# A change to a kernel

A Trainium2 kernel in raw Bass. Each change is traced through the code before it is run; then its result is given, and at the end why.

## The inputs

From the reference program:

~~~python
kernel_name = 'mk_adj_resnorm_d1_adj_r2_74aac1'
_drawn_inputs = setup_inputs
def setup_inputs(seed: int=0):
    np.random.seed(seed)
    _w = jnp.asarray
    def _rec_inputs():
        import jax
        import jax.numpy as jnp
        _gk = jax.random.key(seed)
        x = -9.806e-05 + 1 * jax.random.normal(jax.random.fold_in(_gk, 1), (8192, 128), jnp.float32)
        _w = (1.0 + jnp.arange(8192, dtype=jnp.float32)) ** (-0.5)
        _w = _w / _w.mean()
        _pij = jnp.clip(0.000244141 * _w[:, None] * _w[None, :], 0.0, 1.0)
        _a = jax.random.uniform(jax.random.fold_in(_gk, 2), (8192, 8192)) < _pij
        _a = jnp.logical_or(_a, jnp.eye(8192, dtype=bool))
        _af = _a.astype(jnp.float32)
        _af = _af * jax.random.uniform(jax.random.fold_in(_gk, 3), (8192, 8192), jnp.float32, 0.05, 1)
        adj = _af
        return (x, adj)
    x, adj = _rec_inputs()
    def _L0_gnn_setup():
        import jax, jax.numpy as jnp
        import numpy as np
        def _lap_mul(A, x):
            d = 1.0 / jnp.sqrt(jnp.sum(A, axis=-1))
            return d[:, None] * (A @ (d[:, None] * x))
        key = jax.random.key(seed)
        k1, k2, k3, k4, k5, k6 = jax.random.split(key, 6)
        N, D_IN, D_OUT = (2048, 128, 128)
        x = jax.random.normal(k1, (N, D_IN), dtype=jnp.float32)
        A = jax.random.uniform(k2, (N, N), dtype=jnp.float32)
        s1 = 1.0 / np.sqrt(D_IN)
        W1 = jax.random.uniform(k3, (D_IN, D_OUT), minval=-s1, maxval=s1, dtype=jnp.float32)
        b1 = jax.random.uniform(k4, (D_OUT,), minval=-s1, maxval=s1, dtype=jnp.float32)
        W2 = jax.random.uniform(k5, (D_IN, D_OUT), minval=-s1, maxval=s1, dtype=jnp.float32)
        b2 = jax.random.uniform(k6, (D_OUT,), minval=-s1, maxval=s1, dtype=jnp.float32)
        return {'x': x, 'A': A, 'W1': W1, 'b1': b1, 'W2': W2, 'b2': b2, 'sigma': 1, 'k': 4}
    _L0_gnn_all = _L0_gnn_setup()
    _L0_gnn_in = {k: v for k, v in _L0_gnn_all.items() if k in ('W1', 'b1', 'W2', 'b2')}
    del _L0_gnn_all
    return {'x': x, 'adj': adj, 'L0_gnn_W1': _L0_gnn_in['W1'], 'L0_gnn_b1': _L0_gnn_in['b1'], 'L0_gnn_W2': _L0_gnn_in['W2'], 'L0_gnn_b2': _L0_gnn_in['b2']}
def setup_inputs(seed=0):
    import zlib
    import numpy as np
    out = dict(_drawn_inputs(seed))
    spreads = {}
    factors = {}
    for name, (base, spread) in spreads.items():
        noise = np.random.default_rng([zlib.crc32(name.encode()), seed]).standard_normal(out[name].shape)
        drawn = base * np.exp(spread * noise) if base else spread * noise
        out[name] = jnp.asarray(drawn.astype(out[name].dtype))
    for name, factor in factors.items():
        out[name] = (out[name] * factor).astype(out[name].dtype)
    return out
~~~

## The kernel

This version passes the check below. Parts that the changes do not touch are left out, as marked.

~~~python
import concourse.bass as bass
from concourse import mybir
from contextlib import ExitStack
def resnorm_graph_kernel(nc, x_in, adj_in, w1_in, b1_in, w2_in, b2_in, out):
    fp32 = mybir.dt.float32
    bf16 = mybir.dt.bfloat16
    u32 = mybir.dt.uint32
    fp32r = mybir.dt.float32r
    ALU = mybir.AluOpType
    ACT = mybir.ActivationFunctionType
    X = mybir.AxisListType.X
    ds = bass.ds
    P = 128
    N = P * (x_in.shape[1] // P)
    BLOCKS = N // P
    SB = adj_in.shape[2] // 4
    SUPERS = N // SB
    PER = SB // P
    HALF = PER // 2
    HCOLS = HALF * SB
    BANK = 512
# ... lines 22 to 28 stand in the diff
    PIECES = 8
    PERIOD = 2 * SUPERS
    EARLY = BLOCKS // (2 * SUPERS)
    LATE = SUPERS - EARLY
    SLOTS = 7
    def tri(i):
        return i * (i + 1) // 2
    LOW = tri(SUPERS)
    HIGH = LOW - SUPERS
    TILES1 = SUPERS * SUPERS
# ... lines 39 to 50 stand in the diff
        return (k - 1) * k + j * 2 + h
    def high_column(k, j):
        gg = j + down(k) + 1
        return gg if isinstance(gg, int) else gg.with_bounds(min_val=0, max_val=SUPERS - 1)
    def numbered(m):
        return m, m - 1, m * 2
    def down(k):
        return k * -1 + (SUPERS - 1) if not isinstance(k, int) else SUPERS - 1 - k
    d_row = nc.dram_tensor("d_row", (BLOCKS, P), fp32).ap()
    sq_rows = nc.dram_tensor("sq_rows", (3, BLOCKS, P), bf16).ap()
    y2_rows = nc.dram_tensor("y2_rows", (N, F), fp32).ap()
    ctx = ExitStack()
    with ctx:
        def sb(name, shape, dt=fp32):
            return ctx.enter_context(nc.sbuf_tensor(name, shape, dt))
        def sem(name):
            return ctx.enter_context(nc.semaphore(name))
        base = (nc.sbuf_base + 31) // 32 * 32
        WORD, ROWS = 4, N * 4
        sb("arena", [P, 6 * N + 4 * HALF * F])
        def at(name, offset, shape, dt=fp32):
            return nc.alloc_sbuf_tensor_at(name, shape, dt, offset=base + offset)
        A, B, C, D, E = (i * ROWS for i in range(5))
        y1 = at("y1", A, [P, N])
        conv1_t = at("conv1_t", B, [P, N])
        ring = at("ring", C + 4 * SB * WORD, [P, SLOTS * HCOLS])
        lower_ring = at("lower_ring", C + 4 * SB * WORD, [P, 2 * HCOLS], fp32r)
# ... lines 78 to 84 stand in the diff
        z_l = at("z_l", D, [P, N], fp32r)
        quarters = at("quarters", E, [P, HALF, SB])
        lower_quarters = at("lower_quarters", E, [P, HALF, SB], fp32r)
        y2_now = at("y2_now", E + HCOLS * WORD, [P, 2, HALF * F])
        y2_l = at("y2_l", E + HCOLS * WORD, [P, 2, HALF * F], fp32r)
        x_y2 = at("x_y2", E + (HCOLS + SB) * WORD, [P, SB])
        neg_half_sq = at("neg_half_sq", E + (HCOLS + 2 * SB) * WORD, [P, N // 4], bf16)
        z_stage_h = at("z_stage_h", E + (HCOLS + 3 * SB) * WORD, [P, 2, P], fp32r)
        z_stage_l = at("z_stage_l", E + (HCOLS + 3 * SB + 2 * P) * WORD, [P, 2, P], fp32r)
        conv2_t = at("conv2_t", E + ROWS, [P, N])
# ... lines 95 to 98 left out
        late_ring = at("late_ring", C, [P, 2 * 2 * HCOLS])
        y2_h = at("y2_h", 6 * ROWS, [P, 2, HALF * F], fp32r)
        upper_pieces = [at("upper_piece0", 6 * ROWS + SB * WORD, [P, BANK], fp32r),
                        at("upper_piece1", 6 * ROWS + (SB + BANK) * WORD, [P, BANK], fp32r),
                        at("upper_piece2", E + (HCOLS + 3 * SB + 4 * P) * WORD, [P, BANK], fp32r),
                        sb("upper_piece3", [P, BANK], fp32r)]
        y_stage = at("y_stage", 6 * ROWS + SB * WORD, [P, 2, HALF * F])
        y_stage_h = at("y_stage_h", 6 * ROWS + SB * WORD, [P, 2, HALF * F], fp32r)
        def ring_slot(tile, h, start=0, size=HCOLS):
            return ring[:, ds((tile * 2 + h) % SLOTS * HCOLS + start, size)]
        def whole_slot(v):
            return whole_ring[:, ds(v % 3 * HCOLS, HCOLS)]
        def upper_slot(v, start=0, size=HCOLS):
            return upper_ring[:, ds(v % 2 * HCOLS + start, size)]
        def lower_slot(v, start=0, size=HCOLS):
            return lower_ring[:, ds(v % 2 * HCOLS + start, size)]
        x_res = [y_stage[:, :, :].rearrange("p h n -> p (h n)"), x_y2[:, :]]
        y_stage_l = at("y_stage_l", 6 * ROWS, [P, 2, HALF * F], fp32r)
        rows_t = at("rows_t", 6 * ROWS, [BLOCKS, 3, P])
        rows_bf = at("rows_bf", 6 * ROWS + 3 * P * WORD, [BLOCKS, 3, P], bf16)
        ident = sb("ident", [P, P])
        ones = sb("ones", [P, 1])
# ... lines 121 to 138 left out
        prod_ps = ctx.enter_context(nc.psum_tensor("prod_ps", [P, 2 * SB], fp32))
        score_ps = ctx.enter_context(nc.psum_tensor("score_ps", [P, 2 * SB], fp32))
        sums_ps = score_ps[:, 0:PER]
        z_ps = score_ps[:, SB:2 * SB]
        rows_ps = score_ps[0:BLOCKS, BANK:BANK + P]
        turned_ps = score_ps[:, 0:SB]
        dense_ps = score_ps[:, SB:2 * SB]
        s_const = sem("const_landed")
        s_x = sem("x_landed")
        s_memset = sem("constants_set")
        s_zeroed = sem("conv_zeroed")
        s_tile = [sem("tile_half0_landed"), sem("tile_half1_landed")]
        s_prod_half = sem("product_halves_done")
        s_staged = sem("y_halves_staged")
        s_added = sem("products_added")
        s_upper = sem("upper_halves_ready")
# ... lines 155 to 162 stand in the diff
        s_d = sem("d_steps")
        s_y1 = sem("y1_supers_ready")
        s_dall = sem("d1_transposed")
        s_drows = sem("d_rows_copied")
        s_dstored = sem("d_row_stored")
        s_dbc = sem("d_broadcast_landed")
        s_lap = sem("lap_ready")
        s_zps = sem("z_in_psum")
        s_prez = sem("pre_z_ready")
        s_z = sem("z_supers_ready")
# ... lines 173 to 215 left out
        b2_row = b2_in.rearrange("(a f) -> a f", a=1)
        block = ctx.enter_context(nc.Block())
        @block.sync
        def _(sp):
            sp.dma_start(y1[:, :], x_in).then_inc(s_x, 16)
            def load_half(tile, ii, gg, h, to, free):
                for s, v in free:
                    sp.wait_ge(s, v)
                if not (isinstance(tile, int) and tile == 0):
                    sp.wait_ge(s_tile[h], tile * 16)
# ... lines 226 to 248 stand in the diff
            load_high(1, 0)
            load_high(2, 0)
            load_high(2, 1)
            with sp.Fori(3, SUPERS) as k:
                with sp.Fori(0, k) as j:
                    load_high(k, j)
            sp.wait_ge(s_split, 5)
            sp.dma_start(sq_rows.rearrange("r b p -> b r p"), rows_bf[:, :, :]).then_inc(s_sqst, 16)
            sp.wait_ge(s_sqst, 16)
            sp.wait_ge(s_prod_half, 2 * PROD2)
            sq_flat = sq_rows.rearrange("r (q g b) p -> g r q (b p)", g=4, b=BANK // P)
            for g in range(4):
                sp.dma_start(neg_half_sq[32 * g:32 * g + 3, :].rearrange("r (q c) -> r q c", c=BANK),
# ... lines 262 to 271 left out
            def load_y2(gg, h):
                sp.dma_start(y2_now[:, h, :].rearrange("p (b f) -> p b f", f=F),
                             y2_view[ds(gg, 1), :, h * HALF:(h + 1) * HALF, :].rearrange("a p b f -> p (a b) f")
                             ).then_inc(s_y2now[h], 16)
            def load_quarters(w, gg, h):
                for b in range(HALF):
                    if not (isinstance(w, int) and w == 0):
                        sp.wait_ge(s_piece, w * PIECES + 2 * b - 6)
                    half = (w - gg * PERIOD) * SUPERS - h * (SUPERS - 1) + gg * 2
                    if not isinstance(half, int):
                        half = half.with_bounds(min_val=0, max_val=2 * TILES1 - 1)
# ... lines 283 to 321 left out
            def late_half(m, ii, gg, h, slot_no):
                load_half(m + TILE_LATE, ii, gg, h, late_ring[:, ds(slot_no * (2 * HCOLS) + h * HCOLS, HCOLS)],
                          [(s_prod_half, m * 2 - 3 + h - 2 * BEHIND)])
# ... lines 325 to 356 left out
            sp.wait_ge(s_out, 16 * SUPERS)
        @block.gpsimd
        def _(pool):
            pool.dma_start(w1[:, :], w1_in).then_inc(s_const, 16)
            pool.dma_start(w2[:, :], w2_in).then_inc(s_const, 16)
            pool.dma_start(b1[:, :], b1_in.rearrange("(f a) -> f a", a=1)).then_inc(s_const, 16)
            pool.dma_start(b2[:, :], b2_row.to_broadcast([P, F])).then_inc(s_const, 16)
            nc.gpsimd.memset(ident[:, :], 0.0).then_inc(s_memset, 1)
            pool.wait_ge(s_memset, 1)
            nc.gpsimd.affine_select(out=ident[:, :], in_=ident[:, :], compare_op=ALU.not_equal, fill=1.0, base=0,
# ... lines 367 to 384 stand in the diff
            d_flat = d_row.rearrange("(s b) p -> s (b p)", b=PER)
            def load_d(k):
                if not (isinstance(k, int) and k == 0):
                    pool.wait_ge(s_lap, k)
# ... lines 389 to 395 stand in the diff
            load_d(0)
            lower_y(1, 0)
            load_d(1)
            for j in range(2):
                lower_y(2, j)
            load_d(2)
            with pool.Fori(3, SUPERS) as k:
                for j in range(2):
                    lower_y(k, j)
                load_d(k)
                with pool.Fori(2, k) as j:
                    lower_y(k, j)
            pool.wait_ge(s_prod_half, 2 * PROD2)
            nc.gpsimd.memset(conv2_t[:, :], 0.0).then_inc(s_zeroed, 1)
            def lower_pieces(w):
                for i in range(PIECES):
                    b, at_c = i // 2, ds(i % 2 * BANK, BANK)
# ... lines 413 to 430 left out
                lower_pieces(w)
            pool.wait_ge(s_kept, 2 * BLOCKS)
            pool.wait_ge(s_y2st, 16 * SUPERS)
            for g in range(SUPERS):
                if g >= 2:
                    pool.wait_ge(s_nsum, g - 1)
                for j in range(PER * K):
                    nc.gpsimd.indirect_dma_start(
                        gathered[g % 2][:, j * F:(j + 1) * F], None, y2_rows,
                        bass.IndirectOffsetOnAxis(ap=near[:, g * PER + j // K, j % K:j % K + 1], axis=0)
# ... lines 441 to 463 stand in the diff
            def square(k):
                act.wait_ge(s_z, k + 1)
                nc.scalar.activation(z_sq[:, :], conv1_t[:, ds(down(k) * SB, SB)], ACT.Square).then_inc(s_zsq, 1)
            def upper_y(k, j, h):
                act.wait_ge(s_prod_half, high_half(k, j, h) + (2 * LOW - 1))
                nc.scalar.copy(y_stage_h[:, h, :], y1[:, ds(high_column(k, j) * (PER * F) + h * (HALF * F), HALF * F)]
                               ).then_inc(s_staged, 1)
            def upper_tile_half(k, j, h):
                v = high_half(k, j, h)
                if isinstance(v, int) and v < 2:
                    act.wait_ge(s_prod_half, v + (2 * LOW - 3))
                else:
                    act.wait_ge(s_upper_used, v - 1)
                    act.wait_ge(s_lower, v - 1)
                act.wait_ge(s_tile[h], high_product(k, j)[0] * 16 + (TILE_OF * 16 + 16))
                nc.scalar.copy(upper_slot(v), whole_slot(v)).then_inc(s_upper, 1)
            def upper_parts(k, j, after):
# ... lines 481 to 483 left out
                if after is not None:
                    upper_tile_half(after[0], after[1], 0)
            def upper_z(c):
                nc.scalar.copy(z_h[:, c * SB:(c + 1) * SB], conv1_t[:, c * SB:(c + 1) * SB]).then_inc(s_zh, 1)
# ... lines 488 to 509 left out
            act.wait_ge(s_prod_half, 2 * PROD2)
# ... lines 511 to 517 left out
            def upper_piece(w, i):
                if i % 2 == 0:
                    act.wait_ge(s_quarter[i // 2], w * 16 + 16)
                if not (isinstance(w, int) and w * PIECES + i < 4):
                    act.wait_ge(s_piece, w * PIECES + i - 3)
                nc.scalar.copy(upper_pieces[i % 4][:, :], quarters[:, i // 2, i % 2 * BANK:(i % 2 + 1) * BANK]
                               ).then_inc(s_upiece, 1)
            def upper_y2(gg, h):
                act.wait_ge(s_y2now[h], gg * 16 + 16)
                nc.scalar.copy(y2_h[:, h, :], y2_now[:, h, :]).then_inc(s_y2h, 1)
            def stage_z(t, p):
                nc.scalar.copy(z_stage_h[:, p, :], z_h[:, ds(t * P, P)].bitcast(fp32))
                nc.scalar.copy(z_stage_l[:, p, :], z_l[:, ds(t * P, P)].bitcast(fp32)).then_inc(s_zst, 1)
            def search(t, p, first=False, w=None, y2=None, last=False):
                if not first:
                    act.wait_ge(s_at, t - 1)
                for c in range(PER):
                    act.wait_ge(s_chunk, t * PER + c + 1)
                    nc.scalar.copy(scores[p][:, c * SB:(c + 1) * SB],
# ... lines 537 to 539 left out
                    if w is not None and not (last and c >= PIECES - 2):
                        upper_piece(w + (c + 2) // PIECES, (c + 2) % PIECES)
                    if y2 is not None and c == PIECES // 2:
# ... lines 543 to 554 left out
            act.wait_ge(s_prod_half, 2 * PROD2)
# ... lines 556 to 577 left out
                    if g == 0:
                        searches(start + 6)
                        searches(start + 8)
                searches(n * PERIOD + PERIOD - 2, y2=(n + 1, 0))
                search(n * PERIOD + (PERIOD + LAG), 0, w=n * PERIOD + PERIOD, y2=(n + 1, 1))
                search(n * PERIOD + (PERIOD + LAG + 1), 1, w=n * PERIOD + (PERIOD + 1))
            searches(2 * BEHIND - 2, last=True)
            similarities(SUPERS - 1)
            with act.Fori(0, SUPERS) as g:
                act.wait_ge(s_norm, g * 8 + 7)
# ... lines 588 to 602 stand in the diff
                dve.wait_ge(s_added, m)
                nc.vector.tensor_tensor(target[:, ds(at, SB)], target[:, ds(at, SB)],
                                        prod_ps[:, ds((m % 2) * SB, SB)], ALU.add).then_inc(s_added, 1)
            def finish_rows(ii):
                dve.wait_ge(s_sums, ii + 1)
                nc.vector.tensor_copy(small[:, 0, :], sums_ps).then_inc(s_sums_c, 1)
                nc.vector.tensor_copy(row_sum[:, ds(ii * PER, PER)], sums_ps)
                dve.wait_ge(s_root, ii + 1)
                nc.vector.reciprocal(small[:, 2, :], small[:, 1, :]).then_inc(s_d, 1)
                dve.wait_ge(s_d, ii * 2 + 1)
                nc.vector.tensor_copy(d1[:, ds(ii * PER, PER)], small[:, 2, :]).then_inc(s_d, 1)
# ... lines 614 to 658 stand in the diff
                if not (isinstance(k, int) and k == 0):
                    dve.wait_ge(s_zps, k)
                nc.vector.tensor_tensor(lap_t[:, :], conv1_t[:, ds(down(k) * SB, SB)], d_bcast[:, :],
                                        ALU.mult).then_inc(s_lap, 1)
            def leaky(k):
                dve.wait_ge(s_prez, k + 1)
                nc.vector.scalar_tensor_tensor(conv1_t[:, ds(down(k) * SB, SB)], pre_z[:, :], 0.1, pre_z[:, :],
                                               ALU.mult, ALU.max).then_inc(s_z, 1)
            def copy_sq(k):
                dve.wait_ge(s_sqps, k + 1)
                nc.vector.tensor_copy(sq[:, ds(down(k) * PER, PER)], sums_ps).then_inc(s_sq, 1)
            def lower_tile_parts(k, j):
                for h in range(2):
                    v = high_half(k, j, h)
                    dve.wait_ge(s_upper, v + 1)
                    dve.wait_ge(s_prod_half, v + (2 * LOW - 1))
                    nc.vector.tensor_tensor(lower_slot(v), whole_slot(v), upper_slot(v).bitcast(fp32),
                                            ALU.subtract).then_inc(s_lower, 1)
            lower_tile_parts(1, 0)
            lap(0, LOW)
            leaky(0)
            lower_tile_parts(2, 0)
            add_product(high_product(1, 0), conv1_t, down(1) * SB)
            lap(1, high_product(2, 0)[0])
            lower_tile_parts(2, 1)
            add_product(high_product(2, 0), conv1_t, down(2) * SB)
            leaky(1)
            copy_sq(0)
            with dve.Fori(3, SUPERS) as k:
                lower_tile_parts(k, 0)
                add_product(high_product(k - 1, k - 2), conv1_t, down(k - 1) * SB)
# ... lines 690 to 692 left out
                add_product(high_product(k, 0), conv1_t, down(k) * SB)
                leaky(k - 1)
                with dve.Fori(2, k) as j:
                    lower_tile_parts(k, j)
                    add_product(high_product(k, j - 1), conv1_t, down(k) * SB)
            add_product(high_product(last, last - 1), conv1_t, 0)
            copy_sq(last - 1)
            lap(last, PROD2)
            def lower_z(count, c):
                dve.wait_ge(s_zh, count + 1)
                nc.vector.tensor_tensor(z_l[:, c * SB:(c + 1) * SB], conv1_t[:, c * SB:(c + 1) * SB],
                                        z_h[:, c * SB:(c + 1) * SB].bitcast(fp32), ALU.subtract).then_inc(s_zl, 1)
            split_order = [*range(SPLIT_FIRST, SUPERS), *range(SPLIT_FIRST)]
            for count in range(2):
                lower_z(count, split_order[count])
            leaky(last)
            for count in range(2, 4):
                lower_z(count, split_order[count])
# ... lines 711 to 723 left out
            for count in range(4, SUPERS):
                lower_z(count, split_order[count])
            def search(t, p):
                dve.wait_ge(s_evac, t * PER + PER)
                nc.vector.tensor_copy(gate[:, 0:1], ones[:, :])
# ... lines 729 to 736 left out
            def follow(pair, late=False):
                u = pair - LAG // 2
                m, before, _ = numbered(u + PROD2)
                if late:
                    dve.wait_ge(s_prod_half, m * 2 + (2 - 2 * BEHIND))
                else:
                    dve.wait_ge(s_piece, u * (2 * PIECES) + 2 * PIECES)
                dve.wait_ge(s_added, m)
                target = conv2_t[:, ds((u % SUPERS) * SB, SB)]
                nc.vector.tensor_tensor(target, target, prod_ps[:, ds((m % 2) * SB, SB)], ALU.add
                                        ).then_inc(s_added, 1)
            def new_degrees(g, kept):
                at = ds(g * PER, PER)
                dve.wait_ge(s_kept, kept)
                nc.vector.scalar_tensor_tensor(dist[:, 0], best[:, at, :], -2.0,
                                               sq[:, at].unsqueeze(2).to_broadcast([P, PER, K]),
                                               ALU.mult, ALU.add).then_inc(s_dist, 1)
                dve.wait_ge(s_dist, g * 2 + 1)
                nc.vector.tensor_scalar(dist[:, 0], dist[:, 0], 0.0, EPS_DIST, ALU.max, ALU.add).then_inc(s_dist, 1)
                dve.wait_ge(s_exp, g * 2 + 2)
                nc.vector.tensor_reduce(small[:, 3, :], dist[:, 1], X, ALU.add).then_inc(s_deg, 1)
                nc.vector.tensor_copy(sim[:, at, :], dist[:, 1])
                dve.wait_ge(s_deg, g * 4 + 1)
                nc.vector.tensor_tensor(small[:, 0, :], small[:, 3, :], row_sum[:, at], ALU.add).then_inc(s_deg, 1)
# ... lines 761 to 769 left out
                with dve.Fori(first, PER // 2 - 1) as q:
                    for p in range(2):
                        search(g * PER + q * 2 + 2 + p, p)
                    if with_products:
                        follow(g * (PER // 2) + q + 1)
                search(g * PER + PER, 0)
                new_degrees(g, (g * PER + PER + 1) * 2)
                search(g * PER + PER + 1, 1)
                if with_products:
                    follow(g * (PER // 2) + PER // 2)
# ... lines 780 to 786 stand in the diff
            with dve.Fori(2, SUPERS - 1) as g:
                segment(g, True)
            with dve.Fori((BLOCKS - PER) // 2 + 1, BLOCKS // 2) as pair:
                search(pair * 2, 0)
                search(pair * 2 + 1, 1)
                follow(pair)
            new_degrees(SUPERS - 1, 2 * BLOCKS)
            with dve.Fori(BLOCKS // 2, EARLY * SUPERS + LAG // 2) as pair:
                follow(pair, True)
            def late_sums(g, q, p):
# ... lines 797 to 805 left out
                if not (isinstance(g, int) and g == 0):
                    dve.wait_ge(s_turn, g)
                nc.vector.tensor_reduce(near_sum[:, :].rearrange("p (b f) -> p b f", f=F),
                                        rows.rearrange("p b k f -> p b f k"), X, ALU.add).then_inc(s_nsum, 1)
            def totals(g):
                dve.wait_ge(s_prod_half, g * (2 * LATE) + 2 * (PROD2 + EARLY * SUPERS + LATE - BEHIND))
                nc.vector.tensor_tensor(conv2_t[:, ds(g * SB, SB)], conv2_t[:, ds(g * SB, SB)],
                                        prod_ps[:, ds((g % 2) * SB, SB)], ALU.add).then_inc(s_added, 1)
                dve.wait_ge(s_added, g + (PROD2 + EARLY * SUPERS + 1))
                dve.wait_ge(s_turn, g + 1)
                if not (isinstance(g, int) and g == 0):
                    dve.wait_ge(s_dense, g)
                nc.vector.tensor_tensor(total_t[:, :], turned_ps, conv2_t[:, ds(g * SB, SB)],
                                        ALU.add).then_inc(s_tot, 1)
            def finish(g, q, p):
# ... lines 821 to 830 left out
                nc.vector.tensor_tensor(x3, x3, b2[:, :].unsqueeze(1).to_broadcast([P, PER, F]), ALU.add
# ... lines 832 to 834 left out
                if not (isinstance(g, int) and g == 0):
# ... lines 836 to 838 left out
                step(nc.vector.tensor_tensor(row_out[:, :], row_out[:, :], x_res[p][:, :], ALU.add))
                step(nc.vector.tensor_reduce(stat[:, 0, :], out3, X, ALU.add))
                nc.vector.scalar_tensor_tensor(out3, stat[:, 0, :].unsqueeze(2).to_broadcast([P, PER, F]), -1.0 / F,
                                               out3, ALU.mult, ALU.add).then_inc(s_norm, 1)
# ... lines 843 to 845 left out
                nc.vector.tensor_reduce(stat[:, 0, :], sq3, X, ALU.add).then_inc(s_var, 1)
                dve.wait_ge(s_var, g + 1)
                nc.vector.tensor_scalar(stat[:, 1, :], stat[:, 0, :], 1.0 / F, EPS_NORM, ALU.mult,
                                        ALU.add).then_inc(s_norm, 1)
# ... lines 850 to 854 left out
            dve.wait_ge(s_added, PROD2 + EARLY * SUPERS)
# ... lines 856 to 865 left out
                finish(q * 2, q, 0)
                totals(q * 2 + 1)
            finish(SUPERS - 1, SUPERS // 2 - 1, 1)
        @block.tensor
        def _(pe):
            def half_product(m, tile, h, stationary, moving, start, stop):
                pe.wait_ge(s_tile[h], tile * 16 + 16)
                for b in range(HALF):
                    for c in range(SB // BANK):
                        last = nc.tensor.matmul(
# ... lines 876 to 898 stand in the diff
            pe.wait_ge(s_const, 64)
# ... lines 900 to 922 stand in the diff
                    pe.wait_ge(s_prez, k)
                else:
                    pe.wait_ge(s_drows, 1)
                for c in range(SB // BANK):
                    last = nc.tensor.matmul(z_ps[:, c * BANK:(c + 1) * BANK], w1[:, :],
                                            lap_t[:, c * BANK:(c + 1) * BANK], start=True, stop=True)
                last.then_inc(s_zps, 1)
            def squares(k):
                pe.wait_ge(s_zsq, k + 1)
                if not (isinstance(k, int) and k == 0):
                    pe.wait_ge(s_sq, k)
                for b in range(PER):
                    last = nc.tensor.matmul(sums_ps[:, b:b + 1], z_sq[:, b * P:(b + 1) * P], ones[:, :],
                                            start=True, stop=True)
# ... lines 937 to 951 stand in the diff
                                    prod_ps[:, ds((m % 2) * SB + c * BANK, BANK)], still[:, h, b * F:(b + 1) * F],
                                    moving(v, b * SB + c * BANK, BANK),
                                    start=h == 0 and i == 0 and b == 0, stop=h == 1 and i == 2 and b == HALF - 1)
                        if i == 1:
                            last.then_inc(s_upper_used, 1)
                    last.then_inc(s_prod_half, 1)
            high(1, 0)
            first_layer(0)
            high(2, 0)
            squares(0)
# ... lines 962 to 974 left out
            def search(t, p, first=False, w=None):
                pe.wait_ge(s_zst, t + 1)
                for c in range(PER):
                    if not (first and c < 2):
                        pe.wait_ge(s_evac, t * PER + c - 1)
                    for half in range(SB // BANK):
                        n = c * (SB // BANK) + half
                        grp = 32 * (n % 4)
                        nc.tensor.matmul(score_ps[:, (c % 2) * SB + half * BANK:(c % 2) * SB + (half + 1) * BANK],
                                         ones_bf[grp:grp + 3, :],
                                         neg_half_sq[grp:grp + 3, (n // 4) * BANK:(n // 4 + 1) * BANK],
                                         start=True, stop=False)
                    for i, (still, moving) in enumerate(((z_stage_h, z_h), (z_stage_h, z_l), (z_stage_l, z_h))):
                        for half in range(SB // BANK):
                            n = c * (SB // BANK) + half
                            last = nc.tensor.matmul(
                                score_ps[:, (c % 2) * SB + half * BANK:(c % 2) * SB + (half + 1) * BANK],
                                still[:, p, :], moving[:, n * BANK:(n + 1) * BANK], start=False, stop=(i == 2))
                    last.then_inc(s_chunk, 1)
                    if w is not None:
                        piece(w, p, c)
            def piece(w, h, i):
                u, b, c = w // 2, i // 2, i % 2
                if i == 0:
                    if h == 0:
                        pe.wait_ge(s_added, u + (PROD2 - 1))
                    pe.wait_ge(s_y2l, (w // PERIOD) * 2 + h + 1)
                pe.wait_ge(s_lpiece, w * PIECES + i + 1)
                for n, (still, moving) in enumerate((
                        (y2_h, upper_pieces[i % 4][:, :]), (y2_l, upper_pieces[i % 4][:, :]),
                        (y2_h, lower_quarters[:, b, c * BANK:(c + 1) * BANK]))):
                    last = nc.tensor.matmul(prod_ps[:, ds(((u + PROD2) % 2) * SB + c * BANK, BANK)],
                                            still[:, h, b * F:(b + 1) * F], moving,
                                            start=h == 0 and b == 0 and n == 0,
                                            stop=h == 1 and b == HALF - 1 and n == 2)
                last.then_inc(s_piece, 1)
            def late_follow(pair, h):
                m = pair + (PROD2 - LAG // 2)
                if h == 0:
                    pe.wait_ge(s_added, m - 1)
                half_product(m, m + TILE_LATE, h, lambda b: y2_now[:, h, b * F:(b + 1) * F],
                             lambda at: late_ring[:, ds((m % 2) * (2 * HCOLS) + h * HCOLS + at, BANK)],
# ... lines 1017 to 1031 left out
            def turn(g):
                pe.wait_ge(s_nsum, g + 1)
                if not (isinstance(g, int) and g == 0):
# ... lines 1035 to 1039 left out
            def dense(g):
                pe.wait_ge(s_tot, g + 1)
                if not (isinstance(g, int) and g == 0):
# ... lines 1043 to 1047 left out
            def late_products(ii, after_first):
                pe.wait_ge(s_added, ii + (PROD2 + EARLY * SUPERS - 1))
                for j in range(LATE):
                    m = ii * LATE + j + (PROD2 + EARLY * SUPERS)
                    for h in range(2):
                        half_product(ii, m + TILE_LATE, h,
                                     lambda b: y2_late[:, j * SB + (h * HALF + b) * F:j * SB + (h * HALF + b + 1) * F],
                                     lambda at: late_ring[:, (j % 2 * 2 + h) * HCOLS + at:(j % 2 * 2 + h) * HCOLS + at + BANK],
# ... lines 1056 to 1088 left out
~~~

## The check

Each version is built for the chip and then run in the instruction-level simulator with its race detector on. The run must end, and the outputs must be finite and agree with the reference within bounds. A version can fail by a data race, a semaphore race, a deadlock, NaN or inf, wrong values, a read of memory that it has not written, or a refusal by the build. The simulator fills memory that was never written with NaN and refuses most reads of bytes that still belong to an earlier tile.

## Change 1, to the kernel above

~~~diff
--- before.py
+++ after.py
@@ -22,7 +22,7 @@
     K = 4
     EPS_DIST, EPS_NORM = 1e-10, 1e-5
     F = P
-    LATE_ROW = SUPERS - 2
+    EARLY_SUMS = SUPERS - 3
     SPLIT_FIRST = SUPERS // 2
     LAG = PER + 4
     BEHIND = (BLOCKS - LAG) // 2
@@ -39,12 +39,10 @@
     PROD2 = LOW + HIGH
     TILE_OF = TILES1 - LOW
     TILE_LATE = TILE_OF - BEHIND
-    def upper_tile(ii, gg):
-        return ii * (SUPERS - 1) + gg - 1
-    def lower_tile(ii, gg):
-        return ii * (SUPERS - 1) + gg + (SUPERS - 1)
-    def low_product(ii, gg):
-        return tri(ii) + gg, (ii - 1) * (ii + 2) // 2 + gg, ii * (ii + 1) + gg * 2
+    def columns(ii):
+        return [*range(ii + 1, SUPERS), *range(ii + 1)]
+    def tile_number(ii, gg):
+        return ii * SUPERS + columns(ii).index(gg)
     def high_product(k, j):
         return numbered((k - 1) * k // 2 + j + LOW)
     def high_half(k, j, h):
@@ -78,7 +76,8 @@
         whole_ring = at("whole_ring", C + (4 * SB + 2 * HCOLS) * WORD, [P, 3 * HCOLS])
         upper_ring = at("upper_ring", C + (4 * SB + 5 * HCOLS) * WORD, [P, 2 * HCOLS], fp32r)
         works = [at(f"work{i}", C + i * SB * WORD, [P, SB]) for i in range(4)]
-        partial, acc = works[0:2], works[2]
+        col_acc = at("col_acc", C, [P, HCOLS])
+        col_sum = at("col_sum", 6 * ROWS, [P, SB])
         lap_t, pre_z, z_sq, d_bcast = works
         scores = [at("scores_even", A, [P, N]), at("scores_odd", B, [P, N])]
         z_h = at("z_h", C, [P, N], fp32r)
@@ -155,8 +154,9 @@
         s_upper_used = sem("upper_halves_multiplied")
         s_lower = sem("lower_halves_ready")
         s_ylow = sem("y_lower_halves_staged")
-        s_partial = sem("partial_sums_ready")
-        s_acc = sem("partial_sums_added")
+        s_summed = sem("tile_halves_summed")
+        s_fold = sem("column_sums_folded")
+        s_colsum = sem("column_sums_ready")
         s_sums = sem("row_sums_in_psum")
         s_sums_c = sem("row_sums_copied")
         s_root = sem("roots_ready")
@@ -226,23 +226,23 @@
                 sp.dma_start(to, adj_in[ds((ii * SUPERS + gg) * 2 + h, 1), :, :].rearrange("a p n -> p (a n)")
                              ).then_inc(s_tile[h], 16)
             def halves_multiplied(u):
-                ii, pos = u // (2 * SUPERS), u // 2 % SUPERS
-                gg = pos - (SUPERS - 1 - ii)
-                return 2 * (tri(ii) + gg) + u % 2 + 1 if gg >= 0 else 2 * tri(ii)
+                ii = u // (2 * SUPERS)
+                gg = columns(ii)[u // 2 % SUPERS]
+                return 2 * (tri(ii) + gg) + u % 2 + 1 if gg <= ii else 0
             for n in range(TILES1):
-                ii, pos = n // SUPERS, n % SUPERS
+                ii = n // SUPERS
                 for h in range(2):
                     before = n * 2 + h - SLOTS
-                    free = [(s_partial, before + 1)] if before >= 0 else []
+                    free = [(s_summed, before + 1)] if before >= 0 else []
                     if before >= 0 and halves_multiplied(before) > 0:
                         free.append((s_prod_half, halves_multiplied(before)))
-                    load_half(n, ii, (ii + 1 + pos) % SUPERS, h, ring_slot(n, h), free)
+                    load_half(n, ii, columns(ii)[n % SUPERS], h, ring_slot(n, h), free)
             def load_high(k, j):
                 m = high_product(k, j)[0]
                 for h in range(2):
                     v = high_half(k, j, h)
                     if isinstance(v, int) and v < 3:
-                        free = [(s_prod_half, v + (2 * LOW - SLOTS + 1)), (s_partial, v + (2 * TILES1 - SLOTS + 1))]
+                        free = [(s_prod_half, v + (2 * LOW - SLOTS + 1)), (s_summed, v + (2 * TILES1 - SLOTS + 1))]
                     else:
                         free = [(s_lower, v - 2)]
                     load_half(m + TILE_OF, down(k), high_column(k, j), h, whole_slot(v), free)
@@ -367,18 +367,6 @@
                                     pattern=[[-1, P]], channel_multiplier=1).then_inc(s_memset, 1)
             nc.gpsimd.memset(ones[:, :], 1.0).then_inc(s_memset, 1)
             nc.gpsimd.memset(ones_bf[:, :], 1.0).then_inc(s_memset, 1)
-            nc.gpsimd.memset(conv1_t[:, :], 0.0).then_inc(s_zeroed, 1)
-            def add_partial(count, h):
-                pool.wait_ge(s_partial, count + 1)
-                pool.wait_ge(s_acc, count)
-                nc.gpsimd.tensor_tensor(acc[:, :], acc[:, :], partial[h][:, :], ALU.add).then_inc(s_acc, 1)
-            with pool.Fori(0, SUPERS) as ii:
-                pool.wait_ge(s_sums, ii)
-                pool.wait_ge(s_partial, ii * (2 * SUPERS) + 2)
-                nc.gpsimd.tensor_tensor(acc[:, :], partial[0][:, :], partial[1][:, :], ALU.add).then_inc(s_acc, 2)
-                with pool.Fori(1, SUPERS) as k:
-                    for h in range(2):
-                        add_partial((ii * SUPERS + k) * 2 + h, h)
             pool.wait_ge(s_drows, 1)
             pool.dma_start(d_row, rows_t[:, 0, :]).then_inc(s_dstored, 16)
             pool.wait_ge(s_dstored, 16)
@@ -389,7 +377,7 @@
                 pool.dma_start(d_bcast[:, :], d_flat[ds(down(k), 1), :].to_broadcast([P, SB])).then_inc(s_dbc, 16)
             def lower_y(k, j):
                 for h in range(2):
-                    pool.wait_ge(s_staged, high_half(k, j, h) + (2 * LOW + 1))
+                    pool.wait_ge(s_staged, high_half(k, j, h) + 1)
                     nc.gpsimd.tensor_tensor(
                         y_stage_l[:, h, :], y1[:, ds(high_column(k, j) * (PER * F) + h * (HALF * F), HALF * F)],
                         y_stage_h[:, h, :].bitcast(fp32), ALU.subtract).then_inc(s_ylow, 1)
@@ -441,23 +429,16 @@
                     ).then_inc(s_gath[g % 2], 16)
         @block.scalar
         def _(act):
-            def stage_y(product, gg, ready):
-                act.wait_ge(s_y1, ready)
-                for h in range(2):
-                    if not (isinstance(product[0], int) and product[0] == 0):
-                        act.wait_ge(s_prod_half, product[2] - 1 + h)
-                    nc.scalar.copy(y_stage[:, h, :], y1[:, ds(gg * (PER * F) + h * (HALF * F), HALF * F)]
-                                   ).then_inc(s_staged, 1)
             def root(ii):
                 act.wait_ge(s_sums_c, ii + 1)
                 nc.scalar.activation(small[:, 1, :], small[:, 0, :], ACT.Sqrt).then_inc(s_root, 1)
-            root(0)
-            stage_y(low_product(0, 0), 0, 1)
-            with act.Fori(1, SUPERS) as ii:
-                with act.Fori(0, ii) as gg:
-                    stage_y(low_product(ii, gg), gg, 1)
+            def keep_row(ii):
+                act.wait_ge(s_prod_half, 2 * tri(ii + 1))
+                nc.scalar.copy(conv1_t[:, ii * SB:(ii + 1) * SB], prod_ps[:, ii % 2 * SB:(ii % 2 + 1) * SB]
+                               ).then_inc(s_added, ii + 1)
+            for ii in range(SUPERS):
                 root(ii)
-                stage_y(low_product(ii, ii), ii, ii + 1)
+                keep_row(ii)
             def pre_activation(k):
                 act.wait_ge(s_zps, k + 1)
                 nc.scalar.activation(pre_z[:, :], z_ps, ACT.Identity, bias=b1[:, 0:1]).then_inc(s_prez, 1)
@@ -588,15 +569,6 @@
                 nc.scalar.activation(stat[:, 2, :], stat[:, 1, :], ACT.Sqrt).then_inc(s_nroot, 1)
         @block.vector
         def _(dve):
-            def sum_tile(n):
-                for h in range(2):
-                    dve.wait_ge(s_tile[h], n * 16 + 16)
-                    if not (isinstance(n, int) and n == 0):
-                        dve.wait_ge(s_acc, n * 2 - 1 + h)
-                    nc.vector.tensor_reduce(
-                        partial[h][:, :],
-                        ring_slot(n, h).rearrange("p (b i) -> p i b", b=HALF),
-                        X, ALU.add).then_inc(s_partial, 1)
             def add_product(product, target, at):
                 m, _, halves = product
                 dve.wait_ge(s_prod_half, halves + 2)
@@ -614,45 +586,38 @@
                 v = y1[:, ds(ii * SB, SB)].rearrange("p (b f) -> p b f", f=F)
                 nc.vector.tensor_tensor(v, v, small[:, 2, :].unsqueeze(2).to_broadcast([P, PER, F]),
                                         ALU.mult).then_inc(s_y1, 1)
+            def sum_first(n):
+                for h in range(2):
+                    dve.wait_ge(s_tile[h], n * 16 + 16)
+                if n > 0:
+                    dve.wait_ge(s_colsum, n // SUPERS)
+                nc.vector.tensor_tensor(col_acc[:, :], ring_slot(n, 0), ring_slot(n, 1), ALU.add).then_inc(s_summed, 2)
+            def sum_half(n, h):
+                dve.wait_ge(s_tile[h], n * 16 + 16)
+                dve.wait_ge(s_summed, n * 2 + h)
+                nc.vector.tensor_tensor(col_acc[:, :], col_acc[:, :], ring_slot(n, h), ALU.add).then_inc(s_summed, 1)
+            def fold_row(ii):
+                dve.wait_ge(s_summed, (ii + 1) * (2 * SUPERS))
+                nc.vector.tensor_tensor(col_acc[:, :2 * SB], col_acc[:, :2 * SB], col_acc[:, 2 * SB:],
+                                        ALU.add).then_inc(s_fold, 1)
+                dve.wait_ge(s_fold, ii + 1)
+                if ii > 0:
+                    dve.wait_ge(s_sums, ii)
+                nc.vector.tensor_tensor(col_sum[:, :], col_acc[:, :SB], col_acc[:, SB:2 * SB],
+                                        ALU.add).then_inc(s_colsum, 1)
             dve.wait_ge(s_x, 16)
-            for n in range(SUPERS):
-                sum_tile(n)
-            finish_rows(0)
-            dve.wait_ge(s_zeroed, 1)
-            def sum_row(ii, upper, longer):
-                if upper:
-                    with dve.Fori(ii + 1, SUPERS) as gg:
-                        sum_tile(upper_tile(ii, gg))
-                add_product(low_product(ii - 1, ii - 1), conv1_t, ii * SB - SB)
-                sum_tile(lower_tile(ii, 0))
-                if longer:
-                    with dve.Fori(1, ii) as gg:
-                        sum_tile(lower_tile(ii, gg))
-                        add_product(low_product(ii, gg - 1), conv1_t, ii * SB)
-                sum_tile(lower_tile(ii, ii))
-                finish_rows(ii)
-                add_product(low_product(ii, ii - 1), conv1_t, ii * SB)
-            sum_row(1, True, False)
-            with dve.Fori(2, LATE_ROW) as ii:
-                sum_row(ii, True, True)
-            for ii in range(LATE_ROW, SUPERS):
-                if ii < SUPERS - 1:
-                    with dve.Fori(ii + 1, SUPERS) as gg:
-                        sum_tile(upper_tile(ii, gg))
-                add_product(low_product(ii - 1, ii - 1), conv1_t, ii * SB - SB)
-                sum_tile(lower_tile(ii, 0))
-                with dve.Fori(1, ii - 1) as gg:
-                    sum_tile(lower_tile(ii, gg))
-                    add_product(low_product(ii, gg - 1), conv1_t, ii * SB)
-                sum_tile(lower_tile(ii, ii - 1))
-                sum_tile(lower_tile(ii, ii))
-                add_product(low_product(ii, ii - 2), conv1_t, ii * SB)
-                finish_rows(ii)
-                add_product(low_product(ii, ii - 1), conv1_t, ii * SB)
+            for ii in range(SUPERS):
+                sum_first(ii * SUPERS)
+                if ii > 0:
+                    finish_rows(ii - 1)
+                for pos in range(1, SUPERS):
+                    for h in range(2):
+                        sum_half(ii * SUPERS + pos, h)
+                fold_row(ii)
             last = SUPERS - 1
+            finish_rows(last)
             dve.wait_ge(s_dall, 1)
             nc.vector.tensor_copy(rows_t[:, 0, :], rows_ps).then_inc(s_drows, 1)
-            add_product(numbered(LOW - 1), conv1_t, last * SB)
             def lap(k, added):
                 dve.wait_ge(s_dbc, k * 16 + 16)
                 dve.wait_ge(s_added, added)
@@ -780,7 +745,7 @@
             search(0, 0)
             search(1, 1)
             segment(0, False)
-            dve.wait_ge(s_zeroed, 2)
+            dve.wait_ge(s_zeroed, 1)
             search(PER + 2, 0)
             search(PER + 3, 1)
             segment(1, True, 1)
@@ -876,23 +841,19 @@
                             prod_ps[:, ds((m % 2) * SB + c * BANK, BANK)], stationary(b),
                             moving(b * SB + c * BANK), start=start and b == 0, stop=stop and b == HALF - 1)
                 last.then_inc(s_prod_half, 1)
-            def product(number, tile, between=None):
-                m, before, halves = number
-                if not (isinstance(m, int) and m < 2):
-                    pe.wait_ge(s_added, before)
+            def low_product(ii, gg):
+                pe.wait_ge(s_y1, gg + 1)
                 for h in range(2):
-                    pe.wait_ge(s_staged, halves + h + 1)
-                    half_product(m, tile, h, lambda b: y_stage[:, h, b * F:(b + 1) * F],
-                                 lambda at: ring_slot(tile, h, at, BANK),
-                                 h == 0, h == 1)
-                    if h == 0 and between is not None:
-                        between()
+                    half_product(ii, tile_number(ii, gg), h,
+                                 lambda b: y1[:, (gg * PER + h * HALF + b) * F:(gg * PER + h * HALF + b + 1) * F],
+                                 lambda at: ring_slot(tile_number(ii, gg), h, at, BANK),
+                                 gg == 0 and h == 0, gg == ii and h == 1)
             def row_sums(ii):
-                pe.wait_ge(s_acc, ii * (2 * SUPERS) + 2 * SUPERS)
-                if not (isinstance(ii, int) and ii == 0):
+                pe.wait_ge(s_colsum, ii + 1)
+                if ii > 0:
                     pe.wait_ge(s_d, ii * 2)
                 for b in range(PER):
-                    last = nc.tensor.matmul(sums_ps[:, b:b + 1], acc[:, b * P:(b + 1) * P], ones[:, :],
+                    last = nc.tensor.matmul(sums_ps[:, b:b + 1], col_sum[:, b * P:(b + 1) * P], ones[:, :],
                                             start=True, stop=True)
                 last.then_inc(s_sums, 1)
             pe.wait_ge(s_memset, 4)
@@ -900,23 +861,19 @@
             def transpose_d():
                 pe.wait_ge(s_d, 2 * SUPERS)
                 nc.tensor.matmul(rows_ps, d1[:, :], ident[:, :], start=True, stop=True).then_inc(s_dall, 1)
-            def row(ii, longer, within):
-                if longer:
-                    with pe.Fori(0, ii - 1) as gg:
-                        product(low_product(ii, gg), lower_tile(ii, gg))
-                product(low_product(ii, ii - 1), lower_tile(ii, ii - 1), (lambda: row_sums(ii)) if within else None)
-                if not within:
+            for ii in range(SUPERS):
+                if ii > 1:
+                    pe.wait_ge(s_added, tri(ii - 1))
+                early = ii >= EARLY_SUMS
+                for gg in range(ii):
+                    if early and gg == ii - 1:
+                        row_sums(ii)
+                    low_product(ii, gg)
+                if not early:
                     row_sums(ii)
-                if isinstance(ii, int) and ii == SUPERS - 1:
+                if ii == SUPERS - 1:
                     transpose_d()
-                product(low_product(ii, ii), lower_tile(ii, ii))
-            row_sums(0)
-            product(low_product(0, 0), lower_tile(0, 0))
-            row(1, False, False)
-            with pe.Fori(2, LATE_ROW) as ii:
-                row(ii, True, False)
-            for ii in range(LATE_ROW, SUPERS):
-                row(ii, True, True)
+                low_product(ii, ii)
             def first_layer(k):
                 pe.wait_ge(s_lap, k + 1)
                 if not (isinstance(k, int) and k == 0):
@@ -937,15 +894,15 @@
                 last.then_inc(s_sqps, 1)
             def high(k, j):
                 m, before, _ = high_product(k, j)
-                pe.wait_ge(s_added, before)
+                pe.wait_ge(s_added, tri(SUPERS - 1) if isinstance(k, int) and k == 1 else before)
                 for h in range(2):
                     v = high_half(k, j, h)
-                    passes = ((y_stage_h, upper_slot, s_staged, 2 * LOW), (y_stage_l, upper_slot, s_ylow, 0),
-                              (y_stage_h, lower_slot, s_lower, 0))
-                    for i, (still, moving, ready, earlier) in enumerate(passes):
+                    passes = ((y_stage_h, upper_slot, s_staged), (y_stage_l, upper_slot, s_ylow),
+                              (y_stage_h, lower_slot, s_lower))
+                    for i, (still, moving, ready) in enumerate(passes):
                         if i == 0:
                             pe.wait_ge(s_upper, v + 1)
-                        pe.wait_ge(ready, v + (earlier + 1))
+                        pe.wait_ge(ready, v + 1)
                         for b in range(HALF):
                             for c in range(SB // BANK):
                                 last = nc.tensor.matmul(
~~~

### Trace

**Step 1. The hunks in order.**
- Constants: `LATE_ROW` goes and `EARLY_SUMS = SUPERS - 3` comes in.
- Numbering: `columns` and `tile_number` replace `upper_tile`, `lower_tile` and the shared `low_product`.
- Memory: `col_acc` is placed at C and `col_sum` at 6*ROWS. `partial` and `acc` go.
- Semaphores: `s_summed`, `s_fold` and `s_colsum` replace `s_partial` and `s_acc`.
- SP: ring frees now wait on `s_summed`.
- Pool: the conv1 memset and the partial adds go. `lower_y` loses its 2*LOW offset.
- Scalar: `stage_y` goes. `keep_row` copies `prod_ps` to `conv1_t` and increments `s_added`.
- Vector: `sum_first`, `sum_half` and `fold_row` replace the reductions. Low-half `add_product` calls go, and the `s_zeroed` wait becomes 1.
- Tensor: low products read `y1` directly and accumulate a whole row in PSUM. `high` waits are renumbered.

**Step 2. Sizes and addresses.** Two `[P, 2 * SB]` fp32 PSUM tensors and the drawn 8192 fit SB = 1024: SUPERS = 8, PER = 8, HALF = 4, HCOLS = 4096, BLOCKS = 64, LOW = 36, HIGH = 28, TILES1 = 64. `col_acc` takes 16384 bytes, from 65536 to 81920, and the ring starts exactly at 81920. The ring's seven slots end at 81920 + 114688 = 196608 = 6*ROWS. `col_sum` takes 196608 to 200704, and the arena ends at 204800. Both views fit and neither touches the ring.

**Step 3. Is the tile numbering unchanged?** Old `lower_tile(3,1)` is 3*7+1+7 = 29. New `columns(3)` is [4,5,6,7,0,1,2,3], so gg = 1 has index 5 and the number is 24+5 = 29. Row 0 gives [1..7,0], and gg = 0 is tile 7, as before. The loader uses the same list.

**Step 4. Column sums.** `sum_first(0)` raises `s_summed` to 2. `sum_half(1,0)` waits for 2 and gives 3, and `sum_half(1,1)` waits for 3. Tile 7 ends at 16, which `fold_row(0)` awaits. The first fold adds blocks 2,3 to blocks 0,1 in place. The second waits for `s_fold` 1 and adds block 1 to block 0. With layout "(b i)" this is the required sum over b. At row 1, `sum_first(8)` waits for `s_colsum` 1, so the last reader of `col_acc` is complete. The Trainium skill's Vector engine page warns that DRAIN does not protect a same-engine read-after-write; every such link here has a wait. All operands are fp32 in SBUF, starting at partition 0.

**Step 5. Does `col_sum` meet a live reader?** `fold_row(ii)` waits for `s_sums` ii before writing, so `row_sums(ii-1)` is done. `rows_t` shares its address: Vector writes it after `finish_rows(7)` has waited for `s_sums` 8. `y_stage_l` shares it too, and pool writes it only after `s_drows` and `s_dstored`. The works views over `col_acc` begin with `d_bcast`, also behind `s_drows`, which Vector issues after its last fold. That order holds.

**Step 6. Can the seven slots lock up?** Half u reuses half u-7.
- Row 0: tile 7 has halves 14 and 15. `sum_first(8)` needs halves 16 and 17, freed by 9 and 10, whose multiplied count is 0. Then `finish_rows(0)` gives `s_y1` 1. `low_product(0,0)` runs and frees half 14 for half 21.
- Row 3: `sum_first(32)` needs position 4 half 1 and position 5 half 0, columns 0 and 1. Those products precede `row_sums(3)` and need only `s_y1` 1 and 2.
- Row 4: the same positions are columns 1 and 2, again before `row_sums(4)`.
- Row 7: tile 63 needs position 3 half 1 and position 4 half 0, columns 3 and 4. Tensor issues columns 0..5 before `row_sums(7)`, so the sum completes. Column 6 needs `s_y1` 7, from `finish_rows(6)` after `sum_first(56)`. That tile needs row 6 positions 4 and 5, columns 3 and 4, both before `row_sums(6)`.

Scalar runs `root(7)` after `keep_row(6)`, which needs only row 6's products, issued earlier on Tensor. No cycle appears.

**Step 7. PSUM accumulation.** Row ii uses half ii%2 of `prod_ps`, two banks. `start` is set only at gg = 0, h = 0, b = 0, once for each c, so once per bank. `row_sums` and `transpose_d` sit inside an open group but write `score_ps` banks, so by the PSUM page's zero-region rule they clear nothing of the group. Row 2 waits for `s_added` tri(1) = 1, after `keep_row(0)`. Row 7 waits for 21 = tri(6), after `keep_row(5)`. Scalar therefore always reads the pair that Tensor is not writing.

**Step 8. The handover to `high`.** `keep_row(7)` brings `s_added` to 36. `high(1,0)` is m = 36 in pair 0, last held by row 6, whose copy brings 28 = tri(7), exactly its wait. `high(2,0)` waits for 36, the copy of row 7 in pair 1. Vector's first `s_added` increment waits for 36, so the two incrementing engines never overlap. `lap(0, LOW)` waits for 36 before reading `conv1_t`, and every column of that tensor is written by some `keep_row`. The removed memset leaves nothing unwritten.

**Step 9. Is `y1` scaled before it is multiplied?** `low_product` waits for `s_y1` gg+1, incremented by the scaling instruction itself. The stationary operand is a contiguous fp32 128-column slice at gg*1024 + h*512 + b*128, the same slice formerly staged.

**Step 10. Staging counts.** Without `stage_y`, `upper_y`'s first increment gives `s_staged` 1. `lower_y` and `high` now wait for v+1. For reuse, v = 2 waits for `s_prod_half` 73, the end of high half 0. Pool's sole conv2 memset gives `s_zeroed` 1, matching the new wait. `s_memset` still reaches 4.

**Step 11. Ring reuse in the high phase.** `whole_slot(0)` is ring slot 2, last held by half 121. SP waits for `s_summed` 122 and `s_prod_half` 66; half 121 is column 4, h 1, number 2*(28+4)+2 = 66. `upper_slot(0)` is slot 5, half 124. Scalar has passed `keep_row(7)` at count 72, and Tensor's column 7 needs `s_y1` 8, so every sum is finished. `lower_slot` holds halves 126 and 127, and its waits of 71 and 72 cover them.

**Step 12. Unseen lines.** Lines 95 to 98 and several later ranges are left out. Whether any view there overlaps B early or any wait there uses a removed name cannot be read.

**Step 13. Weighing.** No printed line gives a fault. The riskiest new access is `high(1,0)` writing the pair row 6 used; `pe.wait_ge(s_added, tri(SUPERS - 1) ...)` closes it. Next is the shared `s_added`, closed by Vector's wait for 36. The forecast is a pass.

Verdict before the run: it passes the check (chance of passing: 90 in 100).

### Result

The version passed the check. It also gave the right result on a Trainium2 chip.

## Why change 1 passed

A near version deadlocked:

~~~text
DeadlockException: Deadlock detected!
simulate(): machine quiescent with 43 timeline(s) still parked — deadlock:
  core 0 I-1928: parked on SemWait { wait: SyncWait { sync_type: semaphore, id: 107, ant_name: Some("y_halves_staged"), wait_mode: sem_ge_imm, wait_value: Some(73), wait_reg: None }, receive_overhead_ns: 35 }
  core 0 I-3028: parked on SemWait { wait: SyncWait { sync_type: semaphore, id: 110, ant_name: Some("upper_halves_multiplied"), wait_mode: sem_ge_imm, wait_value: Some(1), wait_reg: None }, receive_overhead_ns: 4 }
[cut]
~~~

From that version to this one:

~~~diff
--- before.py
+++ after.py
@@ -378,5 +378,5 @@
             def lower_y(k, j):
                 for h in range(2):
-                    pool.wait_ge(s_staged, high_half(k, j, h) + (2 * LOW + 1))
+                    pool.wait_ge(s_staged, high_half(k, j, h) + 1)
                     nc.gpsimd.tensor_tensor(
                         y_stage_l[:, h, :], y1[:, ds(high_column(k, j) * (PER * F) + h * (HALF * F), HALF * F)],
@@ -898,10 +898,10 @@
                 for h in range(2):
                     v = high_half(k, j, h)
-                    passes = ((y_stage_h, upper_slot, s_staged, 2 * LOW), (y_stage_l, upper_slot, s_ylow, 0),
-                              (y_stage_h, lower_slot, s_lower, 0))
-                    for i, (still, moving, ready, earlier) in enumerate(passes):
+                    passes = ((y_stage_h, upper_slot, s_staged), (y_stage_l, upper_slot, s_ylow),
+                              (y_stage_h, lower_slot, s_lower))
+                    for i, (still, moving, ready) in enumerate(passes):
                         if i == 0:
                             pe.wait_ge(s_upper, v + 1)
-                        pe.wait_ge(ready, v + (earlier + 1))
+                        pe.wait_ge(ready, v + 1)
                         for b in range(HALF):
                             for c in range(SB // BANK):
~~~

The easiest place to break was the staging count. The removed `stage_y` raised `s_staged` twice for each low product, 72 in all (2 * LOW with LOW = 36). After the change the only printed increments come from `upper_y`, so half v brings the count to v + 1. `lower_y` must wait for `high_half(k, j, h) + 1`, and `high` for `v + 1`; both do.

The near version kept the offset. For half 0 it asked for 0 + 72 + 1 = 73. `upper_y` makes at most 56 increments, and already the first reuse of the stage (v = 2) waits for a high product, so the count stops at 2. The message shows a wait on `y_halves_staged` for 73, likely pool's first `lower_y` or Tensor's first pass in `high(1, 0)`. The wait on `upper_halves_multiplied` for 1 is likely Scalar in `upper_tile_half` at v = 2; Tensor gives that increment only after the second pass of half 0.

The deciding rule comes from the code: a wait's constant must be one that the remaining producers reach, and that they reach no earlier than the awaited increment. The other risks close too. `keep_row` brings `s_added` to 28 before `high(1, 0)` reuses pair 0, and to 36 before Vector adds its own. The ring waits for row ii's own halves, and for the two halves of the next row's `sum_first`, never need a product that follows `row_sums(ii)`.

The trace in hindsight. The forecast was right. Step 10 decided it: with `stage_y` gone, the first `upper_y` gives `s_staged` 1, and both consumers wait for v + 1. It did not follow what a kept offset would do; the near run shows that. Steps 6, 8 and 11 closed the slot, PSUM handover and ring reuse risks with numbers that recount correctly, such as 66 and 122 for half 121. Step 6 left out rows 1, 2 and 5. In row 1 the two halves are columns 6 and 7, which are not multiplied; in row 2 they are column 7, not multiplied, and column 0, before `row_sums(2)`; in row 5 halves 89 and 90 are columns 2 and 3, both before `row_sums(5)`. So nothing changes. Step 12 left views and waits in omitted lines open; the simulator pass settles that they break nothing under the check, and the chip run gave the right result.

To carry over. When a change removes one of several producers of a running semaphore, recount every remaining wait on it, on each engine, from the first increment still made, including offsets that stood for the removed producer.
